# A change to a kernel

A Trainium2 kernel in raw Bass. Each change is traced through the code before it is run; then its result is given, and at the end why.

## The inputs

From the reference program:

~~~python
kernel_name = 'mk_seq_preln_d1_jaxref_r8_eccf03'
_drawn_inputs = setup_inputs
def setup_inputs(seed: int=0):
    np.random.seed(seed)
    _w = jnp.asarray
    def _L0_attn_setup():
        import jax, jax.numpy as jnp
        import numpy as np
        BATCH, SEQ, HIDDEN = (2, 512, 512)
        HEADS, HEAD_DIM, BLOCK = (32, 128, 32)
        LAYER_IDX, N_LAYERS = (1, 32)
        EPS = 1e-05
        def _decays():
            base = 1.0 / 2.0 ** (8.0 / HEADS)
            exponent = jnp.arange(HEADS, dtype=jnp.float32) + 1.0
            factor = 1.0 - LAYER_IDX / (N_LAYERS - 1 + 1e-05) + 1e-05
            slope = (base ** exponent * factor)[:, None, None]
            r = jnp.arange(BLOCK, dtype=jnp.float32) + 1.0
            q_decay = jnp.exp(-slope * r[:, None])
            k_decay = jnp.exp(-slope * (BLOCK - r)[:, None])
            diff = r[:, None] - r[None, :]
            diag = slope[None] * diff[None, None]
            diag = jnp.where(diag >= 0, -diag, -jnp.inf)
            diag_decay = jnp.exp(diag)
            block_decay = jnp.exp(-slope * BLOCK)
            return (q_decay, k_decay, diag_decay, block_decay)
        key = jax.random.key(seed)
        ks = jax.random.split(key, 5)
        s = 0.02
        return {'hidden_states': jax.random.normal(ks[0], (BATCH, SEQ, HIDDEN), jnp.float32), 'qkv_w': jax.random.normal(ks[1], (3 * HEADS * HEAD_DIM, HIDDEN), jnp.float32) * s, 'out_w': jax.random.normal(ks[2], (HIDDEN, HEADS * HEAD_DIM), jnp.float32) * s, 'gate_w': jax.random.normal(ks[3], (HEADS * HEAD_DIM, HIDDEN), jnp.float32) * s, 'norm_w': jnp.ones((HEADS * HEAD_DIM,), jnp.float32)}
    _L0_attn_in = _L0_attn_setup()
    def _L0_ffn_setup():
        import jax, jax.numpy as jnp
        import numpy as np
        TOP_K = 2
        key = jax.random.key(seed)
        k0, k1, k2 = jax.random.split(key, 3)
        B, S, D, H, E = (4, 256, 512, 512, 8)
        sc = 1.0 / np.sqrt(D).astype(np.float32)
        x = jax.random.normal(k0, (B, S, D), dtype=jnp.float32)
        W_gate = jax.random.normal(k1, (D, E), dtype=jnp.float32) * sc
        b_gate = jnp.zeros((E,), dtype=jnp.float32)
        W_e = jax.random.normal(k2, (E, D, H), dtype=jnp.float32) * sc
        b_e = jnp.zeros((E, H), dtype=jnp.float32)
        return {'x': x, 'W_gate': W_gate, 'b_gate': b_gate, 'W_e': W_e, 'b_e': b_e}
    _L0_ffn_in = _L0_ffn_setup()
    _d = {'L0_attn_hidden_states': _L0_attn_in['hidden_states'], 'L0_attn_qkv_w': _L0_attn_in['qkv_w'], 'L0_attn_out_w': _L0_attn_in['out_w'], 'L0_attn_gate_w': _L0_attn_in['gate_w'], 'L0_attn_norm_w': _L0_attn_in['norm_w'], 'L0_ffn_W_gate': _L0_ffn_in['W_gate'], 'L0_ffn_b_gate': _L0_ffn_in['b_gate'], 'L0_ffn_W_e': _L0_ffn_in['W_e'], 'L0_ffn_b_e': _L0_ffn_in['b_e']}
    _x0 = _d['L0_attn_hidden_states']
    _d['L0_attn_hidden_states'] = jax.random.normal(jax.random.fold_in(jax.random.key(seed), 1), (1, 1024, 512), dtype=_x0.dtype)
    del _x0
    return _d
def setup_inputs(seed=0):
    import zlib
    import numpy as np
    out = dict(_drawn_inputs(seed))
    spreads = {'L0_attn_norm_w': (1.0, 0.2), 'L0_ffn_b_gate': (0.0, 0.1), 'L0_ffn_b_e': (0.0, 0.1)}
    factors = {}
    for name, (base, spread) in spreads.items():
        noise = np.random.default_rng([zlib.crc32(name.encode()), seed]).standard_normal(out[name].shape)
        drawn = base * np.exp(spread * noise) if base else spread * noise
        out[name] = jnp.asarray(drawn.astype(out[name].dtype))
    for name, factor in factors.items():
        out[name] = (out[name] * factor).astype(out[name].dtype)
    return out
~~~

## The kernel

This version passes the check below. Parts that the changes do not touch are left out, as marked.

~~~python
from contextlib import ExitStack
import numpy as np
import concourse.bass as bass
from concourse import mybir
from concourse.alu_op_type import AluOpType as ALU
F32 = mybir.dt.float32
F32R = mybir.dt.float32r
BF16 = mybir.dt.bfloat16
I32 = mybir.dt.int32
ACT = mybir.ActivationFunctionType
AX_X = mybir.AxisListType.X
P = 128
TOKENS, HID = 1024, 512
HEADS, HD = 32, 128
EXPERTS, TOP_K = 8, 2
EPS = 1e-5
TILES = TOKENS // P
HC = HID // P
HALF = TOKENS // 2
WCOLS = 3 * HD + 2 * HD
V0 = 3 * HD
BANKS = 6
ORDER = [("q", 0), ("k", 0), ("q", 1), ("k", 1), ("g", 0), ("g", 1)]
COL = {"q": 0, "k": HD, "g": 2 * HD}
PIECES = BANKS * HC // TILES
MASK, QD, KD, BD, NW = 0, HD, 2 * HD, 2 * HD + 1, 2 * HD + 2
CCOLS = 2 * HD + 3
KVN = TILES - 1
LAST = HEADS + 2
FIRST = 4
ROW = HID + 4
IDC = HID
SLOT_TILES = (TOP_K * TOKENS + EXPERTS * (P - 1)) // P
AREA = TOKENS
DUMMY = EXPERTS * AREA // P
TRI = 0
KTH = TRI + EXPERTS * EXPERTS
FULL = KTH + TOP_K
SLOT = FULL + EXPERTS
ENDS = SLOT + SLOT_TILES
BASE = ENDS + EXPERTS * EXPERTS
UPPER = BASE + EXPERTS
RCOLS = UPPER + P
class Phase:
    def __init__(self, base, reg=None):
        self.base, self.reg, self.half = base, reg, base % 2
    def times(self, n, plus=0):
        c = n * self.base + plus
        return c if self.reg is None else self.reg * (2 * n) + c
    def pair(self, n, plus=0):
        c = n * (self.base // 2) + plus
        return c if self.reg is None else self.reg * n + c
    def flags(self):
        if self.reg is not None:
            return True, True, self.half == 1, True
        g = self.base
        return 1 <= g <= HEADS, g < HEADS, self.half == 1 and 3 <= g < HEADS, g >= 2
def need(eng, semaphore, value):
    if not isinstance(value, int) or value > 0:
        eng.wait_ge(semaphore, value)
def layer(nc, x, weights, experts, head_consts, w_gate, b_gate, b_exp, route_consts, out):
    with ExitStack() as ctx:
        def sb(name, shape, dt=F32):
            return ctx.enter_context(nc.sbuf_tensor(name, shape, dt))
        def here():
            return (nc.sbuf_base + 31) // 32 * 32
        def over(name, shape, place, dt=F32):
            return nc.alloc_sbuf_tensor_at(name, shape, dt, offset=place)
        def psum(name):
            return ctx.enter_context(nc.psum_tensor(name, [P, 512], F32))
        def sem(name):
            return ctx.enter_context(nc.semaphore(name))
        early = here()
# ... lines 74 to 81 left out
        qT1, kT1, gT1, qdT1 = (sb(n, [P, TOKENS]) for n in ("qT1", "kT1", "gT1", "qdT1"))
        at_rows = here()
        raw1 = sb("raw1", [P, HC, WCOLS])
        at_hi1 = here()
        wh1 = sb("wh1", [P, HC, WCOLS], F32R)
        at_lo1 = here()
        wl1 = sb("wl1", [P, HC, WCOLS], F32R)
        at_hi0 = here()
        gh = [sb(f"gh{j}", [P, TOKENS], F32R) for j in range(2)]
        at_lo0 = here()
        gl = [sb(f"gl{j}", [P, TOKENS], F32R) for j in range(2)]
        at_turned = here()
        v = sb("v", [P, TILES, 2 * HD])
        raw, wh, wl = [raw0, raw1], [wh0, wh1], [wl0, wl1]
        qT, kT, gT, qdT = [qT0, qT1], [kT0, kT1], [gT0, gT1], [qdT0, qdT1]
        at_x = here()
        xs = sb("xs", [P, TILES, HID])
        yacc = sb("yacc", [P, TILES, ROW])
        cst = [sb(f"cst{j}", [P, CCOLS]) for j in range(2)]
        kn_sb = sb("kn", [P, HD])
        pm_sb = sb("pm", [P, P])
        kv = [sb(f"kv{j}", [P, HD]) for j in range(2)]
        sq = [sb(f"sq{j}", [P, HALF]) for j in range(2)]
        gt = [sb(f"gt{j}", [P, HALF]) for j in range(2)]
        sqacc = sb("sqacc", [P, TOKENS])
        ident = sb("ident", [P, P])
        ones = sb("ones", [P, 2])
        stats = sb("stats", [P, TILES, 6])
        mv = sb("mv", [P, TILES, 2])
        var = sb("var", [P, TILES])
# ... lines 112 to 117 left out
        blank = sb("blank", [P, ROW])
# ... lines 119 to 127 left out
        same = sb("same", [P, 2, EXPERTS, EXPERTS])
        rank = sb("rank", [P, 2, EXPERTS])
        pick = sb("pick", [P, 2, TOP_K, EXPERTS])
        spots = sb("spots", [P, 2, TOP_K])
        slots = sb("slots", [P, TILES, TOP_K], I32)
        full = sb("full", [P, EXPERTS, EXPERTS])
        count = sb("count", [P, EXPERTS])
        ends = sb("ends", [P, EXPERTS])
        past = sb("past", [P, SLOT_TILES, EXPERTS])
        which = sb("which", [P, SLOT_TILES])
        start = sb("start", [P, SLOT_TILES])
        slot_expert = sb("slot_expert", [P, SLOT_TILES], I32)
        slot_tile = sb("slot_tile", [P, SLOT_TILES], I32)
        we = over("we", [P, EXPERTS, HC * HID], early)
        gxh, gxl = ([over(f"{n}{j}", [P, HC, P], at_split + (2 * j + k) * 4 * HC * P, F32R) for j in range(2)]
                    for k, n in enumerate(("gxh", "gxl")))
        be = over("be", [P, EXPERTS, HID], at_bias)
        rows = [over(f"rows{j}", [P, ROW], at_rows + 4 * (HID + 8) * j) for j in range(4)]
        weh = [over(f"weh{j}", [P, HC, HID], at, F32R) for j, at in enumerate((at_hi0, at_hi1, at_x))]
        wel = [over(f"wel{j}", [P, HC, HID], at, F32R)
               for j, at in enumerate((at_lo0, at_lo1, at_x + 4 * HC * HID))]
        xT = [over(f"xT{j}", [P, HC, P], at_turned + 4 * HC * P * j) for j in range(2)]
        z, relu = gt, sq
        ps_proj = [psum(f"ps_proj{j}") for j in range(2)]
        ps_vo = psum("ps_vo")
        ps_t = psum("ps_t")
        ps_s = psum("ps_s")
        ps_kv = psum("ps_kv")
        ps_o = [psum(f"ps_o{j}") for j in range(2)]
        ps_out = [ps_vo, ps_proj[0], ps_proj[1], ps_kv]
        ps_lg = [ps_s, ps_kv]
        slots_at = nc.dram_tensor("slots_at", (DUMMY + 1, P, ROW), F32).ap()
        slot_rows = slots_at.rearrange("n p c -> (n p) c")
        x_in = [sem(f"x_in{t}") for t in range(TILES)]
        raw_in = [sem(f"raw_in{j}") for j in range(2)]
        cst_in = [sem(f"cst_in{j}") for j in range(2)]
        small_in = sem("small_in")
        blank_made = sem("blank_made")
        ids_made = sem("ids_made")
        blanked = sem("blanked")
        we_in = sem("we_in")
        be_in = sem("be_in")
        out_sent = sem("out_sent")
        ident_made = sem("ident_made")
        zeroed = sem("zeroed")
        yacc_zeroed = sem("yacc_zeroed")
# ... lines 174 to 202 left out
        x2_ready = sem("x2_ready")
# ... lines 204 to 211 left out
        slot_ready = sem("slot_ready")
        scattered = sem("scattered")
        total_done = sem("total_done")
        plan_ready = sem("plan_ready")
        rows_in = [sem(f"rows_in{j}") for j in range(4)]
        gt_turned = sem("gt_turned")
        gxh_ready = sem("gxh_ready")
        gxl_ready = sem("gxl_ready")
        weh_ready = sem("weh_ready")
        wel_ready = sem("wel_ready")
        wel_rest = sem("wel_rest")
        f_done = sem("f_done")
        z_ready = sem("z_ready")
        relu_ready = sem("relu_ready")
        f_added = sem("f_added")
        step = sem("step")
        block = ctx.enter_context(nc.Block())
        G1 = TILES // 2
        G2 = 2
        GROUPS = TILES // G2
        WLAST = LAST // 2
        TAIL = (HEADS - 1) * TILES
        PAIRED = (HEADS // 2 - 1) * TILES
        PRE = 2
        ps_y = [ps_vo, ps_proj[0], ps_proj[1]]
        def chunk_buffers(project, s):
            if project or s % 2 == 0 or s > 4:
                return ps_t, ps_s, kn_sb, pm_sb
            return ps_proj[0], ps_proj[1], kT[0][:, 0:HD], kT[0][:, HD:HD + P]
        def loop(engine):
            return nc.Fori(0, (HEADS - FIRST) // 2, engines=[engine], hint_back_edge=True)
        @block.sync
        def _(sp):
            for t in range(G1):
                sp.dma_start(xs[:, t, :], x[t * P:(t + 1) * P, :]).then_inc(x_in[t], 16)
            sp.dma_start(raw[0][:, :, :], weights[0]).then_inc(raw_in[0], 16)
            for t in range(G1, TILES):
                sp.dma_start(xs[:, t, :], x[t * P:(t + 1) * P, :]).then_inc(x_in[t], 16)
            sp.dma_start(raw[1][:, :, :], weights[1]).then_inc(raw_in[1], 16)
            sp.dma_start(bg[:, :], b_gate.broadcast_to([P, EXPERTS])).then_inc(small_in, 16)
            sp.dma_start(rc[:, :], route_consts).then_inc(small_in, 16)
            sp.dma_start(wg[:, :, :], w_gate).then_inc(small_in, 16)
            sp.wait_ge(blank_made, 2)
            def phase(g):
                attend, project, goes_out, before = g.flags()
                j = g.half
                if project:
                    if before:
                        need(sp, gl_ready, g.times(2, -2))
                    sp.dma_start(cst[j][:, :], head_consts[g.times(1)]).then_inc(cst_in[j], 16)
                    need(sp, w_lo[j], g.pair(HC, HC))
                    sp.dma_start(raw[j][:, :, :], weights[g.times(1, 2)]).then_inc(raw_in[j], 16)
                    for k in range(2):
                        sp.dma_start(slots_at[g.times(2, k)], blank[:, :]).then_inc(blanked, 16)
            for g in range(FIRST):
                phase(Phase(g))
            with loop(mybir.EngineType.SP) as r:
                phase(Phase(FIRST, r))
                phase(Phase(FIRST + 1, r))
            sp.dma_start(slots_at[DUMMY], blank[:, :]).then_inc(blanked, 16)
            sp.wait_ge(w_lo[0], HC * WLAST)
            sp.wait_ge(proj_done, BANKS * HEADS)
            sp.wait_ge(v_done, TILES * HEADS // 2)
            sp.wait_ge(s_done, TAIL)
            sp.wait_ge(qd_ready, 2 * (HEADS - 1))
            for e in range(EXPERTS):
                sp.dma_start(we[:, e, :], experts[e]).then_inc(we_in, 16)
            sp.wait_ge(s_done, TILES * HEADS)
            sp.wait_ge(o_done, 2 * HEADS)
            sp.wait_ge(gt_ready, 2 * HEADS)
            sp.dma_start(be[:, :, :].rearrange("p e h -> p (e h)"),
                         b_exp.broadcast_to([P, EXPERTS * HID])).then_inc(be_in, 16)
            for t in range(TILES):
                sp.wait_ge(x2_ready, t + 1)
                sp.dma_start(out[t * P:(t + 1) * P, :], xs[:, t, :]).then_inc(out_sent, 16)
            sp.wait_ge(plan_ready, 2)
            sp.wait_ge(scattered, 16 * TILES * TOP_K)
            for n in range(SLOT_TILES):
                at = nc.sync.value_load(slot_tile[0:1, n:n + 1], min_val=0, max_val=DUMMY)
                if n >= 4:
                    sp.wait_ge(f_added, 16 * (n - 3))
                sp.dma_start(rows[n % 4][:, :], slots_at[at]).then_inc(rows_in[n % 4], 16)
            sp.wait_ge(out_sent, 16 * TILES)
        @block.gpsimd
        def _(pool):
            nc.gpsimd.memset(ident[:, :], 0.0).then_inc(ident_made, 1)
            pool.wait_ge(ident_made, 1)
            nc.gpsimd.affine_select(out=ident[:, :], in_=ident[:, :], compare_op=ALU.not_equal, fill=1.0,
                                    base=0, pattern=[[-1, P]], channel_multiplier=1).then_inc(ident_made, 1)
            nc.gpsimd.memset(ones[:, :], 1.0).then_inc(zeroed, 1)
            nc.gpsimd.memset(sqacc[:, :], 0.0).then_inc(zeroed, 1)
            nc.gpsimd.memset(blank[:, :], 0.0).then_inc(blank_made, 1)
            pool.wait_ge(blank_made, 1)
            nc.gpsimd.iota(blank[:, IDC:IDC + 1].bitcast(I32), [[0, 1]], base=TOKENS,
                           channel_multiplier=1).then_inc(blank_made, 1)
            for c in range(HC):
                pool.wait_ge(w_hi[0], c + 1)
                nc.gpsimd.tensor_tensor(wl[0][:, c, :], raw[0][:, c, :], wh[0][:, c, :].bitcast(F32),
                                        ALU.subtract).then_inc(w_lo[0], 1)
            pool.wait_ge(zeroed, 2)
            pool.wait_ge(xt_done, TILES)
            nc.gpsimd.memset(yacc[:, :, :], 0.0).then_inc(yacc_zeroed, 1)
            pool.wait_ge(yacc_zeroed, 1)
            nc.gpsimd.iota(yacc[:, :, IDC].bitcast(I32), [[P, TILES]], base=0,
                           channel_multiplier=1).then_inc(ids_made, 1)
            pool.wait_ge(small_in, 3 * 16)
            nc.gpsimd.tensor_copy(upper[:, :], rc[:, UPPER:UPPER + P]).then_inc(bits_ready, 1)
            nc.gpsimd.tensor_copy(base[:, :], rc[:, BASE:BASE + EXPERTS]).then_inc(bits_ready, 1)
            nc.gpsimd.memset(every[:, :], 1.0).then_inc(bits_ready, 1)
            def add_squares(g, head, k):
                pool.wait_ge(sq_ready, g.times(2, 2 * head + k + 1))
                need(pool, sq_added, g.times(2, 2 * head + k))
                cols = slice(k * HALF, (k + 1) * HALF)
                nc.gpsimd.tensor_tensor(sqacc[:, cols], sqacc[:, cols], sq[k][:, :], ALU.add).then_inc(sq_added, 1)
            def phase(g):
                attend, project, goes_out, before = g.flags()
                j = g.half
                if before:
                    add_squares(g, -2, 1)
                if project:
                    pool.wait_ge(cst_in[j], g.pair(16, 16))
                    for k in range(2):
                        pool.wait_ge(proj_ready, g.times(BANKS, 2 * k + 1))
                        cols = slice(k * HALF, (k + 1) * HALF)
                        nc.gpsimd.tensor_tensor(
                            qdT[j][:, cols].rearrange("p (c i) -> p c i", i=P),
                            qT[j][:, cols].rearrange("p (c i) -> p c i", i=P),
                            cst[j][:, QD:QD + P].unsqueeze(1).broadcast_to([P, HALF // P, P]),
                            ALU.mult).then_inc(qd_ready, 1)
                if attend:
                    add_squares(g, -1, 0)
            for g in range(FIRST):
                phase(Phase(g))
            with loop(mybir.EngineType.Pool) as r:
                phase(Phase(FIRST, r))
                phase(Phase(FIRST + 1, r))
            for g in (HEADS, HEADS + 1):
                phase(Phase(g))
            for t in range(G1, TILES):
                pool.wait_ge(y_scaled, t - G1 + 1)
                nc.gpsimd.tensor_tensor(xs[:, t, :], xs[:, t, :], yacc[:, t, 0:HID], ALU.add).then_inc(y_based, 1)
            pool.wait_ge(ids_made, 1)
            pool.wait_ge(blanked, 16 * (DUMMY + 1))
            for t in range(TILES):
                pool.wait_ge(xn_ready, TILES + t + 1)
                pool.wait_ge(slot_ready, t // G2 + 1)
                for k in range(TOP_K):
                    nc.gpsimd.indirect_dma_start(
                        slot_rows, bass.IndirectOffsetOnAxis(ap=slots[:, t, k:k + 1], axis=0),
                        yacc[:, t, :], None).then_inc(scattered, 16)
            def rest_lo(n):
                e = nc.gpsimd.value_load(slot_expert[0:1, n:n + 1], min_val=0, max_val=EXPERTS - 1)
                pool.wait_ge(weh_ready, 2 * n + 2)
                if n >= 3:
                    pool.wait_ge(f_done, n - 2)
                nc.gpsimd.tensor_tensor(wel[n % 3][:, HC - 1, :], we[:, e, (HC - 1) * HID:HC * HID],
                                        weh[n % 3][:, HC - 1, :].bitcast(F32), ALU.subtract).then_inc(wel_rest, 1)
            pool.wait_ge(plan_ready, 2)
            rest_lo(0)
            rest_lo(1)
            for n in range(SLOT_TILES):
                if n + 2 < SLOT_TILES:
                    rest_lo(n + 2)
                pool.wait_ge(relu_ready, n + 1)
                pool.wait_ge(rows_in[n % 4], 16 * (n // 4 + 1))
                if n == 0:
                    pool.wait_ge(out_sent, 16 * TILES)
                else:
                    pool.wait_ge(f_added, 16 * n)
                nc.gpsimd.indirect_dma_start(
                    out, bass.IndirectOffsetOnAxis(ap=rows[n % 4][:, IDC:IDC + 1].bitcast(I32), axis=0),
                    relu[n % 2][:, :], None, compute_op=ALU.add).then_inc(f_added, 16)
            pool.wait_ge(f_added, 16 * SLOT_TILES)
        @block.scalar
        def _(act):
            def roots(cols, count):
                act.wait_ge(var_ready, count)
                nc.scalar.activation(root[:, cols], var[:, cols], ACT.Sqrt).then_inc(root_ready, 1)
            def x_hi(n):
                t = n % TILES
                act.wait_ge(xt_done, n + 1)
                nc.scalar.activation(xh[:, :, t * P:(t + 1) * P],
                                     ps_o[n % 2][:, :].rearrange("p (c i) -> p c i", i=P),
                                     ACT.Copy).then_inc(xh_ready, 1)
            def w_hi_chunk(j, c, cols=WCOLS):
                nc.scalar.activation(wh[j][:, c, 0:cols], raw[j][:, c, 0:cols], ACT.Copy).then_inc(w_hi[j], 1)
# ... lines 398 to 401 left out
                def squares(head, k):
                    act.wait_ge(o_done, g.times(2, 2 * head + k + 1))
                    need(act, sq_added, g.times(2, 2 * head + k - 1))
                    nc.scalar.activation(sq[k][:, :], ps_o[k][:, :], ACT.Square).then_inc(sq_ready, 1)
                def gated_hi(head, k):
                    m = (j + head) % 2
                    act.wait_ge(gt_ready, g.times(2, 2 * head + k + 1))
                    nc.scalar.activation(gh[m][:, k * HALF:(k + 1) * HALF], gt[k][:, :], ACT.Copy,
                                         scale=cst[m][:, NW:NW + 1]).then_inc(gh_ready, 1)
# ... lines 411 to 480 left out
            def scale_y(t):
                act.wait_ge(rs_ready, 2)
                nc.scalar.activation(yacc[:, t, 0:HID], yacc[:, t, 0:HID], ACT.Copy,
                                     scale=rs[:, t:t + 1]).then_inc(y_scaled, 1)
            def x2_root(m):
                roots(slice(m * G2, (m + 1) * G2), PRE + 2 + m + (m > 0))
            def x2_norm(m):
                act.wait_ge(norm_ready, m + 1)
                for t in range(m * G2, (m + 1) * G2):
                    nc.scalar.activation(yacc[:, t, 0:HID], xs[:, t, :], ACT.Identity, bias=negm[:, t:t + 1],
                                         scale=rstd[:, t:t + 1]).then_inc(xn_ready, 1)
            def turned(t):
                act.wait_ge(xt_done, TILES + t + 1)
                if t >= 2:
                    act.wait_ge(logit_done, t - 1)
                nc.scalar.activation(xT[t % 2][:, :, :], ps_o[t % 2][:, :].rearrange("p (c i) -> p c i", i=P),
                                     ACT.Copy).then_inc(xT_ready, 1)
            def expert_hi(n):
                e = nc.scalar.value_load(slot_expert[0:1, n:n + 1], min_val=0, max_val=EXPERTS - 1)
                if n >= 3:
                    act.wait_ge(f_done, n - 2)
                if n == 2:
                    act.wait_ge(out_sent, 16 * TILES)
                for k in range(2):
                    cols = slice(k * 2 * HID, (k + 1) * 2 * HID)
                    nc.scalar.activation(weh[n % 3][:, 2 * k:2 * k + 2, :].rearrange("p c h -> p (c h)"),
                                         we[:, e, cols], ACT.Copy).then_inc(weh_ready, 1)
            def gathered_hi(n):
                act.wait_ge(gt_turned, n + 1)
                if n >= 2:
                    act.wait_ge(f_done, n - 1)
                nc.scalar.activation(gxh[n % 2][:, :, :], ps_o[n % 2][:, :].rearrange("p (c i) -> p c i", i=P),
                                     ACT.Copy).then_inc(gxh_ready, 1)
            def weigh(n):
                act.wait_ge(z_ready, n + 1)
                if n >= 2:
                    act.wait_ge(f_added, 16 * (n - 1))
                nc.scalar.activation(relu[n % 2][:, :], z[n % 2][:, :], ACT.Relu,
                                     scale=1.0 / TOP_K).then_inc(relu_ready, 1)
            x2_root(0)
            roots(slice(G1, TILES), PRE + 3)
            x2_norm(0)
            turned(0)
            turned(1)
            scale_y(G1)
            scale_y(G1 + 1)
            x2_root(1)
            x2_norm(1)
            turned(2)
# ... lines 530 to 532 left out
            for m in range(2, GROUPS):
# ... lines 534 to 536 left out
                turned(2 * m + 1)
            act.wait_ge(plan_ready, 2)
            act.wait_ge(we_in, 16 * EXPERTS)
            act.wait_ge(y_done, PAIRED + TILES)
# ... lines 541 to 550 left out
        def _(dve):
            links = [0]
            def link(ins):
                links[0] += 1
                ins.then_inc(step, 1)
                dve.wait_ge(step, links[0])
            def inverse_root(cols, count, dst):
                dve.wait_ge(root_ready, count)
                link(nc.vector.reciprocal(inv[:, cols], root[:, cols]))
                link(nc.vector.tensor_tensor(tmp[:, cols], inv[:, cols], inv[:, cols], ALU.mult))
                link(nc.vector.tensor_tensor(tmp[:, cols], tmp[:, cols], var[:, cols], ALU.mult))
                link(nc.vector.tensor_scalar(tmp[:, cols], tmp[:, cols], -0.5, 1.5, ALU.mult, ALU.add))
                link(nc.vector.tensor_tensor(dst[:, cols], inv[:, cols], tmp[:, cols], ALU.mult))
            def norm_stats(t):
                link(nc.vector.bn_stats(stats[:, t, :], xs[:, t, :]))
                link(nc.vector.bn_aggr(mv[:, t, :], stats[:, t, :]))
            def variances(cols):
                nc.vector.tensor_scalar(var[:, cols], mv[:, cols, 1], EPS, None, ALU.add).then_inc(var_ready, 1)
            def normalise(cols, count):
                inverse_root(cols, count, rstd)
                for t in range(cols.start, cols.stop):
                    nc.vector.tensor_scalar(yacc[:, t, 0:HID], xs[:, t, :], mv[:, t, 0:1], rstd[:, t:t + 1],
                                            ALU.subtract, ALU.mult).then_inc(xn_ready, 1)
            def x_lo(n):
                t = n % TILES
                dve.wait_ge(xh_ready, n + 1)
                cols = slice(t * P, (t + 1) * P)
                nc.vector.tensor_tensor(xl[:, :, cols], ps_o[n % 2][:, :].rearrange("p (c i) -> p c i", i=P),
                                        xh[:, :, cols].bitcast(F32), ALU.subtract).then_inc(xl_ready, 1)
            def w_lo_chunk(j, c, count, cols=WCOLS):
                dve.wait_ge(w_hi[j], count)
                nc.vector.tensor_tensor(wl[j][:, c, 0:cols], raw[j][:, c, 0:cols],
                                        wh[j][:, c, 0:cols].bitcast(F32), ALU.subtract).then_inc(w_lo[j], 1)
            def phase(g):
                attend, project, goes_out, before = g.flags()
                j = g.half
                prev = 1 - j
                def gated(head, k):
                    m = (j + head) % 2
                    dve.wait_ge(sq_ready, g.times(2, 2 * head + k + 1))
                    dve.wait_ge(proj_ready, g.times(BANKS, BANKS * head + 5 + k))
                    nc.vector.scalar_tensor_tensor(gt[k][:, :], gT[m][:, k * HALF:(k + 1) * HALF], 1.0,
                                                   ps_o[k][:, :], ALU.add, ALU.mult).then_inc(gt_ready, 1)
                def gated_lo(head, k):
                    m = (j + head) % 2
                    cols = slice(k * HALF, (k + 1) * HALF)
                    dve.wait_ge(gh_ready, g.times(2, 2 * head + k + 1))
                    nc.vector.scalar_tensor_tensor(gl[m][:, cols], gt[k][:, :], cst[m][:, NW:NW + 1],
                                                   gh[m][:, cols].bitcast(F32),
                                                   ALU.mult, ALU.subtract).then_inc(gl_ready, 1)
                def add_y(t):
                    if g.reg is None and g.base == 3 and t == 0:
                        dve.wait_ge(yacc_zeroed, 1)
                    dve.wait_ge(y_done, g.pair(TILES, t + 1 - TILES))
                    nc.vector.tensor_tensor(yacc[:, t, 0:HID], yacc[:, t, 0:HID], ps_vo[:, :], ALU.add).then_inc(y_added, 1)
                for s in range(TILES):
                    if attend:
                        if s == 0:
                            dve.wait_ge(cst_in[prev], g.pair(16, 16 * j))
                        dve.wait_ge(s_done, g.times(TILES, s + 1 - TILES))
                        _, pss, _, pm = chunk_buffers(project, s)
                        nc.vector.tensor_tensor(pm[:, :], pss[:, 0:P], cst[prev][:, MASK:MASK + P],
                                                ALU.mult).then_inc(pm_ready, 1)
                    if goes_out and s >= 1:
                        add_y(s - 1)
                    if before and s == 0:
                        gated(-2, 1)
                    if attend and s == 4:
                        gated(-1, 0)
                    if before and s == 1:
                        gated_lo(-2, 1)
                    if attend and s == 5:
                        gated_lo(-1, 0)
                    if attend and s < KVN:
                        dve.wait_ge(kv_done, g.times(KVN, s + 1 - KVN))
                        if s == 0:
                            nc.vector.tensor_copy(kv[1][:, :], ps_kv[:, 0:HD]).then_inc(kv_ready, 1)
                        else:
                            dve.wait_ge(kv_ready, g.times(KVN, s - KVN))
                            nc.vector.scalar_tensor_tensor(kv[(s + 1) % 2][:, :], kv[s % 2][:, :],
                                                           cst[prev][:, BD:BD + 1], ps_kv[:, 0:HD],
                                                           ALU.mult, ALU.add).then_inc(kv_ready, 1)
                    if g.reg is None and g.base == HEADS and s == 1:
                        dve.wait_ge(w_hi[1], HC * (WLAST - 1) + 1)
                        nc.vector.tensor_tensor(wl[1][:, :, V0:], raw[1][:, :, V0:], wh[1][:, :, V0:].bitcast(F32),
                                                ALU.subtract).then_inc(w_lo[1], 1)
                    elif s % 2 == 1 and (g.reg is not None or g.base + 1 < HEADS):
                        c = s // 2
                        w_lo_chunk(prev, c, g.pair(HC, c + 1 + HC * j))
                if goes_out:
                    add_y(TILES - 1)
# ... lines 642 to 660 left out
            def rms(k):
                cols = slice(k * G1, (k + 1) * G1)
                dve.wait_ge(rms_done, k + 1)
                nc.vector.tensor_scalar(var[:, cols], ps_o[k][:, 0:2 * G1:2], 1.0 / (HEADS * HD), EPS,
                                        ALU.mult, ALU.add).then_inc(var_ready, 1)
                inverse_root(cols, PRE + 1 + 2 * k, rs)
                nc.vector.tensor_scalar(rs[:, cols], rs[:, cols], 0.5, None, ALU.mult).then_inc(rs_ready, 1)
                dve.wait_ge(rs_ready, k + 1)
            def x2(t):
                dve.wait_ge(y_done, PAIRED + t + 1)
                if t >= G1:
                    dve.wait_ge(y_based, t - G1 + 1)
                nc.vector.scalar_tensor_tensor(xs[:, t, :], ps_y[t % 3][:, :], rs[:, t:t + 1], xs[:, t, :],
                                               ALU.mult, ALU.add).then_inc(x2_ready, 1)
                dve.wait_ge(x2_ready, t + 1)
            def group_x2(m):
                for t in range(m * G2, (m + 1) * G2):
                    x2(t)
                    norm_stats(t)
                variances(slice(m * G2, (m + 1) * G2))
            def group_norm(m):
                cols = slice(m * G2, (m + 1) * G2)
                inverse_root(cols, PRE + 2 + m + (m > 0), rstd)
                nc.vector.scalar_tensor_tensor(negm[:, cols], mv[:, cols, 0], -1.0, rstd[:, cols],
                                               ALU.mult, ALU.mult).then_inc(norm_ready, 1)
# ... lines 686 to 705 left out
            def place(m):
                pairs = [P, G2, TOP_K, EXPERTS]
                dve.wait_ge(place_done, G2 * (m + 1))
                spot = ps_t[:, 0:G2 * EXPERTS].rearrange("p (t e) -> p t e", t=G2).unsqueeze(2).broadcast_to(pairs)
                link(nc.vector.tensor_tensor(pick[:, :, :, :], pick[:, :, :, :], spot, ALU.mult))
                link(nc.vector.tensor_reduce(spots[:, :, :], pick[:, :, :, :], AX_X, ALU.add))
                nc.vector.tensor_copy(slots[:, m * G2:(m + 1) * G2, :], spots[:, :, :]).then_inc(slot_ready, 1)
            def plan():
                grid = [P, EXPERTS, EXPERTS]
# ... lines 715 to 718 left out
                upto = rc[:, ENDS:ENDS + EXPERTS * EXPERTS].rearrange("p (a b) -> p a b", a=EXPERTS)
                link(nc.vector.tensor_tensor(full[:, :, :], upto, count[:, :].unsqueeze(1).broadcast_to(grid), ALU.mult))
                link(nc.vector.tensor_reduce(ends[:, :], full[:, :, :], AX_X, ALU.add))
                wide = [P, SLOT_TILES, EXPERTS]
                numbers = rc[:, SLOT:SLOT + SLOT_TILES]
                link(nc.vector.tensor_tensor(past[:, :, :], ends[:, :].unsqueeze(1).broadcast_to(wide),
                                             numbers.unsqueeze(2).broadcast_to(wide), ALU.is_le))
                link(nc.vector.tensor_reduce(which[:, :], past[:, :, :], AX_X, ALU.add))
                nc.vector.tensor_scalar(slot_expert[:, :], which[:, :], float(EXPERTS - 1), None,
                                        ALU.min).then_inc(plan_ready, 1)
                link(nc.vector.tensor_tensor(past[:, :, :], past[:, :, :], count[:, :].unsqueeze(1).broadcast_to(wide), ALU.mult))
                link(nc.vector.tensor_reduce(start[:, :], past[:, :, :], AX_X, ALU.add))
                link(nc.vector.scalar_tensor_tensor(which[:, :], which[:, :], float(AREA // P), numbers, ALU.mult, ALU.add))
                link(nc.vector.tensor_tensor(start[:, :], which[:, :], start[:, :], ALU.subtract))
                nc.vector.tensor_scalar(slot_tile[:, :], start[:, :], float(DUMMY), None, ALU.min).then_inc(plan_ready, 1)
            def expert_lo(n):
                e = nc.vector.value_load(slot_expert[0:1, n:n + 1], min_val=0, max_val=EXPERTS - 1)
                if n >= 3:
                    dve.wait_ge(f_done, n - 2)
                for c0, c1 in ((0, 2), (2, 3)):
                    dve.wait_ge(weh_ready, 2 * n + 1 + c0 // 2)
                    nc.vector.tensor_tensor(wel[n % 3][:, c0:c1, :].rearrange("p c h -> p (c h)"),
                                            we[:, e, c0 * HID:c1 * HID],
                                            weh[n % 3][:, c0:c1, :].rearrange("p c h -> p (c h)").bitcast(F32),
                                            ALU.subtract).then_inc(wel_ready, 1)
                return e
            def gathered_lo(n):
                dve.wait_ge(gxh_ready, n + 1)
                if n >= 2:
                    dve.wait_ge(f_done, n - 1)
                nc.vector.tensor_tensor(gxl[n % 2][:, :, :], ps_o[n % 2][:, :].rearrange("p (c i) -> p c i", i=P),
                                        gxh[n % 2][:, :, :].bitcast(F32), ALU.subtract).then_inc(gxl_ready, 1)
            def add_bias(n, e):
                dve.wait_ge(f_done, n + 1)
                if n >= 2:
                    dve.wait_ge(relu_ready, n - 1)
                nc.vector.tensor_tensor(z[n % 2][:, :], ps_out[n % 4][:, :], be[:, e, :], ALU.add).then_inc(z_ready, 1)
            phase(Phase(HEADS))
            rms(0)
# ... lines 758 to 775 left out
            plan()
            dve.wait_ge(plan_ready, 2)
            dve.wait_ge(we_in, 16 * EXPERTS)
            dve.wait_ge(be_in, 16)
            held = [expert_lo(0), expert_lo(1)]
            gathered_lo(0)
            for n in range(SLOT_TILES):
                if n + 2 < SLOT_TILES:
                    held.append(expert_lo(n + 2))
                if n + 1 < SLOT_TILES:
                    gathered_lo(n + 1)
                add_bias(n, held[n])
        @block.tensor
        def _(pe):
            def three(ps, stat, mov, first, last):
                nc.tensor.matmul(ps, stat[0], mov[1], start=first, stop=False)
                nc.tensor.matmul(ps, stat[0], mov[0], start=False, stop=False)
                return nc.tensor.matmul(ps, stat[1], mov[0], start=False, stop=last)
            def transpose_x(n):
                t = n % TILES
                pe.wait_ge(xn_ready, n + 1)
                if n >= 2:
                    pe.wait_ge(xl_ready, n - 1)
                for c in range(HC):
                    last = nc.tensor.transpose(ps_o[n % 2][:, c * P:(c + 1) * P],
                                               yacc[:, t, c * P:(c + 1) * P], ident[:, :])
                last.then_inc(xt_done, 1)
            def phase(g):
# ... lines 804 to 806 left out
                def scores(s):
                    pst, pss = chunk_buffers(True, s)[0:2]
                    cols = slice(s * P, (s + 1) * P)
                    used = s - TILES
                    need(pe, kn_ready, g.times(TILES, used))
                    nc.tensor.transpose(pst[:, 0:HD], kT[prev][:, cols], ident[:, :]).then_inc(t_done, 1)
                    need(pe, pm_ready, g.times(TILES, used))
                    nc.tensor.matmul(pss[:, 0:P], kT[prev][:, cols], qT[prev][:, cols],
                                     start=True, stop=True).then_inc(s_done, 1)
                for s in range(TILES):
# ... lines 817 to 825 left out
                    if project:
                        for n in range(PIECES * s, PIECES * (s + 1)):
                            b, c = n // HC, n % HC
                            what, th = ORDER[b]
                            if g.reg is None and g.base == 0 and c == 0 and b in (0, 2):
                                pe.wait_ge(xl_ready, G1 if b == 0 else TILES)
                            if b == 0:
                                pe.wait_ge(w_lo[j], g.pair(HC, c + 1))
# ... lines 834 to 927 left out
            def base_tile(t):
                if t == 0:
                    pe.wait_ge(y_added, PAIRED)
                if t == 1:
                    pe.wait_ge(kn_ready, TAIL + 4)
                if t == 2:
                    pe.wait_ge(pm_ready, TAIL + 4)
                if t >= 3:
                    pe.wait_ge(x2_ready, t - 2)
                nc.tensor.matmul(ps_y[t % 3][:, :], ident[:, :], yacc[:, t, 0:HID], start=True, stop=False)
            def out_tile(t):
# ... lines 939 to 942 left out
                if t >= G1:
                    pe.wait_ge(x2_ready, t - 2)
                tile = slice(t * P, (t + 1) * P)
                w = slice(V0, V0 + 2 * HD)
# ... lines 947 to 952 left out
            def rms(k):
                pe.wait_ge(zeroed, 2)
                pe.wait_ge(gt_ready, 2 * HEADS - 1 + k)
                pe.wait_ge(sq_added, 2 * HEADS - 1 + k)
                for i in range(G1):
                    t = k * G1 + i
                    last = nc.tensor.matmul(ps_o[k][:, 2 * i:2 * i + 2], sqacc[:, t * P:(t + 1) * P], ones[:, :],
                                            start=True, stop=True)
                last.then_inc(rms_done, 1)
            def turn_x2(t):
                pe.wait_ge(xn_ready, TILES + t + 1)
                if t < 2:
                    pe.wait_ge(rs_ready, t + 1)
                else:
                    pe.wait_ge(xT_ready, t - 1)
                for c in range(HC):
                    last = nc.tensor.transpose(ps_o[t % 2][:, c * P:(c + 1) * P],
                                               yacc[:, t, c * P:(c + 1) * P], ident[:, :])
                last.then_inc(xt_done, 1)
# ... lines 972 to 999 left out
            def totals():
                pe.wait_ge(sel_ready, GROUPS)
                for u in range(TILES):
                    last = nc.tensor.matmul(ps_s[:, 0:EXPERTS], every[:, :], sel[:, u, :],
                                            start=u == 0, stop=u == TILES - 1)
                last.then_inc(total_done, 1)
            def turn_rows(n):
                pe.wait_ge(rows_in[n % 4], 16 * (n // 4 + 1))
                if n >= 2:
                    pe.wait_ge(gxl_ready, n - 1)
                else:
                    pe.wait_ge(xT_ready, TILES)
                for c in range(HC):
                    last = nc.tensor.transpose(ps_o[n % 2][:, c * P:(c + 1) * P],
                                               rows[n % 4][:, c * P:(c + 1) * P], ident[:, :])
                last.then_inc(gt_turned, 1)
            def expert_tile(n):
                pe.wait_ge(gxl_ready, n + 1)
                if n == 0:
                    pe.wait_ge(x2_ready, TILES)
                    pe.wait_ge(sel_ready, GROUPS)
                if n >= 4:
                    pe.wait_ge(z_ready, n - 3)
                for c in range(HC):
                    if c in (0, 2):
                        pe.wait_ge(wel_ready, 2 * n + 1 + c // 2)
                    if c == HC - 1:
                        pe.wait_ge(wel_rest, n + 1)
# ... lines 1028 to 1101 left out
def route_constants():
    c = np.zeros((P, RCOLS), np.float32)
    c[:, TRI:KTH] = np.tril(np.ones((EXPERTS, EXPERTS)), -1).reshape(-1)
    c[:, KTH:FULL] = np.arange(TOP_K)
    c[:, FULL:SLOT] = P * np.arange(EXPERTS)
    c[:, SLOT:ENDS] = np.arange(SLOT_TILES)
    c[:, ENDS:BASE] = np.tril(np.ones((EXPERTS, EXPERTS))).reshape(-1)
    c[0, BASE:UPPER] = AREA * np.arange(EXPERTS)
    c[:, UPPER:] = np.triu(np.ones((P, P)), 1)
    return c
def kernel(**inputs):
# ... lines 1113 to 1116 left out
    def transposed(w):
        return w.T.reshape(HC, P, -1).transpose(1, 0, 2)
# ... lines 1119 to 1122 left out
    for g in range(LAST):
# ... lines 1124 to 1130 left out
        if g % 2 == 1 and g >= 3:
            for m in range(2):
                h = g - 3 + m
                w = out_w[:, h * HD:(h + 1) * HD].T
                weights[g, :, 2 * m:2 * m + 2, V0:V0 + 2 * HD] = w.reshape(HD, 2, 2 * HD)
    experts = a["ffn_W_e"].reshape(EXPERTS, HC, P, HID).transpose(0, 2, 1, 3).reshape(EXPERTS, P, HC * HID)
    w_gate = a["ffn_W_gate"].reshape(HC, P, EXPERTS).transpose(1, 0, 2)
    norm_w = a["attn_norm_w"].reshape(HEADS, HD, 1)
    consts = np.concatenate([head_constants(), norm_w], axis=2)
    arrays = {
        "x": x, "weights": weights, "experts": experts, "head_consts": consts,
        "w_gate": w_gate, "b_gate": a["ffn_b_gate"].reshape(1, EXPERTS),
        "b_exp": a["ffn_b_e"].reshape(1, EXPERTS * HID),
        "route_consts": route_constants(),
    }
    arrays = {k: np.ascontiguousarray(val) for k, val in arrays.items()}
    nc = bacc.Bacc("TRN2", target_bir_lowering=False, num_devices=1)
    aps = [nc.dram_tensor(k, val.shape, F32, kind="ExternalInput").ap() for k, val in arrays.items()]
    out = nc.dram_tensor("out", (TOKENS + P, HID), F32, kind="ExternalOutput").ap()
    layer(nc, *aps, out)
    r = run_bass_kernel_spmd(nc, [arrays], core_ids=[0])
    return r.results[0]["out"][0:TOKENS].reshape(1, TOKENS, HID)
~~~

## The check

Each version is built for the chip and then run in the instruction-level simulator with its race detector on. The run must end, and the outputs must be finite and agree with the reference within bounds. A version can fail by a data race, a semaphore race, a deadlock, NaN or inf, wrong values, a read of memory that it has not written, or a refusal by the build. The simulator fills memory that was never written with NaN and refuses most reads of bytes that still belong to an earlier tile.

## Change 1, to the kernel above

~~~diff
--- before.py
+++ after.py
@@ -94,8 +94,8 @@
         v = sb("v", [P, TILES, 2 * HD])
         raw, wh, wl = [raw0, raw1], [wh0, wh1], [wl0, wl1]
         qT, kT, gT, qdT = [qT0, qT1], [kT0, kT1], [gT0, gT1], [qdT0, qdT1]
-        at_x = here()
         xs = sb("xs", [P, TILES, HID])
+        at_turn = here()
         yacc = sb("yacc", [P, TILES, ROW])
         cst = [sb(f"cst{j}", [P, CCOLS]) for j in range(2)]
         kn_sb = sb("kn", [P, HD])
@@ -143,11 +143,12 @@
                     for k, n in enumerate(("gxh", "gxl")))
         be = over("be", [P, EXPERTS, HID], at_bias)
         rows = [over(f"rows{j}", [P, ROW], at_rows + 4 * (HID + 8) * j) for j in range(4)]
-        weh = [over(f"weh{j}", [P, HC, HID], at, F32R) for j, at in enumerate((at_hi0, at_hi1, at_x))]
+        weh = [over(f"weh{j}", [P, HC, HID], at, F32R) for j, at in enumerate((at_hi0, at_hi1, at_turn))]
         wel = [over(f"wel{j}", [P, HC, HID], at, F32R)
-               for j, at in enumerate((at_lo0, at_lo1, at_x + 4 * HC * HID))]
+               for j, at in enumerate((at_lo0, at_lo1, at_turn + 4 * HC * HID))]
         xT = [over(f"xT{j}", [P, HC, P], at_turned + 4 * HC * P * j) for j in range(2)]
         z, relu = gt, sq
+        both = [over(f"both{t}", [P, TOP_K, HID], early + 4 * TOP_K * HID * t) for t in range(TILES)]
         ps_proj = [psum(f"ps_proj{j}") for j in range(2)]
         ps_vo = psum("ps_vo")
         ps_t = psum("ps_t")
@@ -158,6 +159,8 @@
         ps_lg = [ps_s, ps_kv]
         slots_at = nc.dram_tensor("slots_at", (DUMMY + 1, P, ROW), F32).ap()
         slot_rows = slots_at.rearrange("n p c -> (n p) c")
+        y_at = nc.dram_tensor("y_at", (DUMMY + 1, P, HID), F32).ap()
+        y_rows = y_at.rearrange("n p c -> (n p) c")
         x_in = [sem(f"x_in{t}") for t in range(TILES)]
         raw_in = [sem(f"raw_in{j}") for j in range(2)]
         cst_in = [sem(f"cst_in{j}") for j in range(2)]
@@ -224,6 +227,8 @@
         z_ready = sem("z_ready")
         relu_ready = sem("relu_ready")
         f_added = sem("f_added")
+        y_sent = [sem(f"y_sent{j}") for j in range(2)]
+        both_in = [sem(f"both_in{t}") for t in range(TILES)]
         step = sem("step")
         block = ctx.enter_context(nc.Block())
         G1 = TILES // 2
@@ -281,16 +286,24 @@
             sp.wait_ge(gt_ready, 2 * HEADS)
             sp.dma_start(be[:, :, :].rearrange("p e h -> p (e h)"),
                          b_exp.broadcast_to([P, EXPERTS * HID])).then_inc(be_in, 16)
-            for t in range(TILES):
-                sp.wait_ge(x2_ready, t + 1)
-                sp.dma_start(out[t * P:(t + 1) * P, :], xs[:, t, :]).then_inc(out_sent, 16)
             sp.wait_ge(plan_ready, 2)
             sp.wait_ge(scattered, 16 * TILES * TOP_K)
+            places = []
+            def fetch(n):
+                places.append(nc.sync.value_load(slot_tile[0:1, n:n + 1], min_val=0, max_val=DUMMY))
+                if n >= 4:
+                    sp.wait_ge(gt_turned, n - 3)
+                sp.dma_start(rows[n % 4][:, 0:HID], slots_at[places[n]][:, 0:HID]).then_inc(rows_in[n % 4], 16)
+            for n in range(4):
+                fetch(n)
             for n in range(SLOT_TILES):
-                at = nc.sync.value_load(slot_tile[0:1, n:n + 1], min_val=0, max_val=DUMMY)
-                if n >= 4:
-                    sp.wait_ge(f_added, 16 * (n - 3))
-                sp.dma_start(rows[n % 4][:, :], slots_at[at]).then_inc(rows_in[n % 4], 16)
+                sp.wait_ge(relu_ready, n + 1)
+                sp.dma_start(y_at[places[n]], relu[n % 2][:, :]).then_inc(y_sent[n % 2], 16)
+                if n + 4 < SLOT_TILES:
+                    fetch(n + 4)
+            for t in range(TILES):
+                sp.wait_ge(f_added, TOP_K * (t + 1))
+                sp.dma_start(out[t * P:(t + 1) * P, :], xs[:, t, :]).then_inc(out_sent, 16)
             sp.wait_ge(out_sent, 16 * TILES)
         @block.gpsimd
         def _(pool):
@@ -372,16 +385,14 @@
             for n in range(SLOT_TILES):
                 if n + 2 < SLOT_TILES:
                     rest_lo(n + 2)
-                pool.wait_ge(relu_ready, n + 1)
-                pool.wait_ge(rows_in[n % 4], 16 * (n // 4 + 1))
-                if n == 0:
-                    pool.wait_ge(out_sent, 16 * TILES)
-                else:
-                    pool.wait_ge(f_added, 16 * n)
-                nc.gpsimd.indirect_dma_start(
-                    out, bass.IndirectOffsetOnAxis(ap=rows[n % 4][:, IDC:IDC + 1].bitcast(I32), axis=0),
-                    relu[n % 2][:, :], None, compute_op=ALU.add).then_inc(f_added, 16)
-            pool.wait_ge(f_added, 16 * SLOT_TILES)
+            for k in range(2):
+                pool.wait_ge(y_sent[k], 16 * ((SLOT_TILES + 1 - k) // 2))
+            pool.wait_ge(wel_ready, 2 * SLOT_TILES)
+            for t in range(TILES):
+                for k in range(TOP_K):
+                    nc.gpsimd.indirect_dma_start(
+                        both[t][:, k, :], None, y_rows,
+                        bass.IndirectOffsetOnAxis(ap=slots[:, t, k:k + 1], axis=0)).then_inc(both_in[t], 16)
         @block.scalar
         def _(act):
             def roots(cols, count):
@@ -500,7 +511,7 @@
                 if n >= 3:
                     act.wait_ge(f_done, n - 2)
                 if n == 2:
-                    act.wait_ge(out_sent, 16 * TILES)
+                    act.wait_ge(scattered, 16 * TILES * TOP_K)
                 for k in range(2):
                     cols = slice(k * 2 * HID, (k + 1) * 2 * HID)
                     nc.scalar.activation(weh[n % 3][:, 2 * k:2 * k + 2, :].rearrange("p c h -> p (c h)"),
@@ -514,7 +525,7 @@
             def weigh(n):
                 act.wait_ge(z_ready, n + 1)
                 if n >= 2:
-                    act.wait_ge(f_added, 16 * (n - 1))
+                    act.wait_ge(y_sent[n % 2], 16 * (n // 2))
                 nc.scalar.activation(relu[n % 2][:, :], z[n % 2][:, :], ACT.Relu,
                                      scale=1.0 / TOP_K).then_inc(relu_ready, 1)
             x2_root(0)
@@ -785,6 +796,12 @@
                 if n + 1 < SLOT_TILES:
                     gathered_lo(n + 1)
                 add_bias(n, held[n])
+            for t in range(TILES):
+                dve.wait_ge(both_in[t], 16 * TOP_K)
+                for k in range(TOP_K):
+                    if k:
+                        dve.wait_ge(f_added, TOP_K * t + k)
+                    nc.vector.tensor_tensor(xs[:, t, :], xs[:, t, :], both[t][:, k, :], ALU.add).then_inc(f_added, 1)
         @block.tensor
         def _(pe):
             def three(ps, stat, mov, first, last):
@@ -1146,7 +1163,7 @@
     arrays = {k: np.ascontiguousarray(val) for k, val in arrays.items()}
     nc = bacc.Bacc("TRN2", target_bir_lowering=False, num_devices=1)
     aps = [nc.dram_tensor(k, val.shape, F32, kind="ExternalInput").ap() for k, val in arrays.items()]
-    out = nc.dram_tensor("out", (TOKENS + P, HID), F32, kind="ExternalOutput").ap()
+    out = nc.dram_tensor("out", (TOKENS, HID), F32, kind="ExternalOutput").ap()
     layer(nc, *aps, out)
     r = run_bass_kernel_spmd(nc, [arrays], core_ids=[0])
-    return r.results[0]["out"][0:TOKENS].reshape(1, TOKENS, HID)
+    return r.results[0]["out"].reshape(1, TOKENS, HID)
~~~

### Trace

1. Hunks in order.
- `at_x` goes and `at_turn` appears after `xs`, so `weh[2]`/`wel[2]` move from the bytes of `xs` to those of `yacc`.
- `both` is eight [P, 2, 512] views from `early`, over `we`.
- New DRAM tensor `y_at` has DUMMY+1 tiles; new semaphores are `y_sent[2]` and `both_in[8]`.
- SP drops the early `out` writes. It fetches `rows`, stores `relu` to `y_at`, and writes `out` last.
- Pool drops the accumulating scatter, waits, and gathers into `both`.
- Act waits on `scattered` in `expert_hi(2)` and on `y_sent` in `weigh`.
- DVE adds `both` into `xs` and increments `f_added` by 1.
- `out` shrinks to TOKENS rows.

2. Constants. SLOT_TILES = (2048 + 8·127)//128 = 3064//128 = 23. DUMMY = 8·1024/128 = 64, so `y_at` has tiles 0 to 64. Even tiles 0 to 22 number 12 and odd tiles 1 to 21 number 11.

3. Does the third expert buffer fit and is its place free? `weh[2]` and `wel[2]` take 8192 + 8192 = 16384 bytes; `yacc` takes 8·516·4 = 16512. The last readers of `yacc` are the 16 scatters and the `turn_x2` transposes. Act waits `scattered` ≥ 256, the sum of all 16 scatters, and its own `turned(7)` waited for `xt_done` 16. DVE writes `wel[2]` only after `weh_ready` 5, and Pool after 6, both downstream of that wait. The place is free by `act.wait_ge(scattered, 16 * TILES * TOP_K)`.

4. Can that wait hang? Pool issues the scatters before any `rest_lo`, needing `xn_ready`, `slot_ready` and `blanked`. None of these comes from `expert_hi`, so no cycle is visible here.

5. Removed waits on SP: the `x2_ready` loop is gone, so do the first `rows` writes still follow the reads of `raw1`? `scattered` 256 follows `xn_ready` 16, which follows all of `x2`, hence the output projections and the weight splits. Those writes also sit behind `plan_ready`.

6. Row fetching. Fetch 4 comes after `relu_ready` 1 and waits `gt_turned` 1; fetch 22 waits `gt_turned` 19, so tile 18 has left `rows[2]`. Each `rows_in[j]` gets its next increment only after PE consumed the previous one, so no two DMAs share a count in flight. Only columns 0:512 are loaded, and `turn_rows` reads only columns 0:512. The identity column's reader was removed. This part holds.

7. `relu` reuse. `weigh(2)` waits `y_sent[0]` ≥ 16, which store 0 gives. Store 2 cannot be issued before `relu_ready` 3, so it cannot contribute. `weigh(22)` waits 16·11, the eleven stores 0 to 20. The counts are exact, and the buffer is drained before it is overwritten.

8. Deadlock in the tile loop? Store n needs relu n, which needs store n-2. Fetch n+4 needs turn n, which needs fetch n, issued four steps earlier. `weigh` no longer waits on Pool, and `rest_lo` waits only on Act and `f_done`. The full PE and Act loops are left out, but no cycle appears in the printed waits.

9. Where do the 23 stores land? `sp.dma_start(y_at[places[n]], relu[n % 2][:, :])` uses `slot_tile`, which `plan` ends with `min(start, DUMMY)`. For a tile past the last used one, `which` is 8, so `start` = 8·8 + n − (used tiles) ≥ 64 and the place is 64. All unused tiles therefore store to `y_at[64]`. Part of `plan` is left out, but the printed clamp and `past` product give this.

10. How many are unused? The used count is the sum over experts of ceil(c_e/128) with Σc_e = 2048. That is 16 plus the padding; average padding is near 8·64 = 512 rows, so about 20 used and tiles 20, 21 and 22 unused. Two or more unused tiles require a used count of at most 21, which is likely for these inputs but cannot be computed on paper.

11. Are stores to tile 64 ordered? Take n = 20, 21, 22. Store 22 needs relu 22, which waits `y_sent[0]` for store 20, so that pair is ordered. Store 21 needs relu 21, which waits `y_sent[1]` ≥ 16·10, meaning store 19. SP before store 21 waits `relu_ready` 22, and `fetch` is no longer called for n ≥ 19. Nothing waits for store 20. The Trainium skill's DMA page states that two DMAs, even on one queue and engine, may finish their writes out of order and that only the completion semaphore orders them. Stores 20 and 21 write the same 128 rows of DRAM with no order, and likewise 21 and 22. The rows are never gathered, so values would not show it; a race detector working on addresses can. The removed code had `pool.wait_ge(f_added, 16 * n)`, which serialised the accumulating scatters, and that wait went away.

12. The gather. Pool waits `y_sent[0]` ≥ 192 and `y_sent[1]` ≥ 176, all stores. A token's slot lies in a used tile, so each gathered row was written. The index tile `slots` was covered by the earlier `slot_ready` waits.

13. `both` spans 8·4096 = 32768 bytes, within the 65536 of `we`. DVE's reads end by `wel_ready` 46; Act's precede them through `weh_ready`. Pool's own last `rest_lo` precedes the final store through `wel_rest` 23, the matmul, `z` and `relu`. The bytes are free. `both_in[t]` is awaited at 32, the full sum of two DMAs.

14. The final adds. For t = 0, k = 1 waits `f_added` 1; for t = 7, 15. SP waits 2 up to 16, then stores `xs`. `xs` is no longer overlaid, holds x2, and gains both halves already scaled by 1/2. The value is right, and `out` has exactly 1024 written rows.

15. Weighing. Buffers, counts and arithmetic close. The one open place is adjacent stores to `y_at[DUMMY]`: a write after write that no wait orders whenever two or more tiles are unused. It is met before the gather. The remaining doubt is whether the detector treats one queue's DMAs as ordered, and the token counts. The forecast is a data race in DRAM, with a pass as the alternative.

Verdict before the run: it fails with a data race (chance of passing: 40 in 100).

### Result

The version failed with a data race.

~~~text
RaceCondition: Single-core race (core 0)
WRITE(y_at) without proper synchronization with prior op WRITE(y_at) that updates y_sent0 to 176, but this WRITE only waited on y_sent0 >= 160. Both are SDMA packets (numbered per (queue, engine) ring, over the whole run, in the order their producers registered them): prior is packets on HWDGE queue of SP (qSPDynamicHW) engines 0,1,2,3,4,5,6,7,8,9,10,11,12,13,14,15 (#194 on engine 0); current is packets on HWDGE queue of SP (qSPDynamicHW) engines 0,1,2,3,4,5,6,7,8,9,10,11,12,13,14,15 (#195 on engine 0): same ring (engine 0), but no packet from #194 up to (not including) #195 carries DMB or WB, [cut]
Prior Instruction I-676 :  SP DMACopy out=[dt.float32@y_at_set:R[SP_tmp_674][[512, 128], [1, 512]], R64[SP_bcreg1_lo:SP_bcreg1_hi]] in=[dt.float32@sq0_set:[[512, 128], [1, 512]], R64[SP_bcreg1_lo:SP_bcreg1_hi]] queue=qSPDynamicHW mode=Copy oob_is_err=True cce_op=AluOpType.bypass single_packet=False ant_dge_precooked=True  update:S[y_sent0]+=16
Current Instruction I-682 :  SP DMACopy out=[dt.float32@y_at_set:R[SP_tmp_680][[512, 128], [1, 512]], R64[SP_bcreg1_lo:SP_bcreg1_hi]] in=[dt.float32@sq1_set:[[512, 128], [1, 512]], R64[SP_bcreg1_lo:SP_bcreg1_hi]] queue=qSPDynamicHW mode=Copy oob_is_err=True cce_op=AluOpType.bypass single_packet=False ant_dge_precooked=True  update:S[y_sent1]+=16
~~~

## Trying a fix

Step 11 found this fault. I-676 is store 20 (`sq0`, the eleventh increment of `y_sent0`, 176); I-682 is store 21 (`sq1`). The 160 is store 18's count. The message is cut after "DMB or WB". SP must await store n-1 before issuing store n.

~~~diff
--- before.py
+++ after.py
@@ -299,4 +299,6 @@
             for n in range(SLOT_TILES):
                 sp.wait_ge(relu_ready, n + 1)
+                if n >= 1:
+                    sp.wait_ge(y_sent[(n - 1) % 2], 16 * ((n - 1) // 2 + 1))
                 sp.dma_start(y_at[places[n]], relu[n % 2][:, :]).then_inc(y_sent[n % 2], 16)
                 if n + 4 < SLOT_TILES:
~~~

Store 21 now waits for `y_sent[0]` at 176, and store 22 for `y_sent[1]` at 176, so the shared tile 64 has one write in flight. Each awaited store was issued earlier by SP and needs nothing later, so no cycle arises, and the next increment of that semaphore follows the wait. The remaining risk is a hidden fault in the gathers or final adds, which the first run did not reach; their counts and places close. Chance of passing: 87 in 100.

The patched version passed the check.

The run confirms that completion waits between adjacent stores remove the reported race and that nothing later fails the check; the patched version was not run on a chip. The patch cures the fault but adds more order than needed. "SP must await store n-1 before issuing store n" holds only where both tiles are unused, which can happen only for n of 17 or more, since at least 16 tiles are used. The waits at n = 1 to 16 only give up the overlap of adjacent stores.

## Why change 1 failed

A DMA that writes bytes which an earlier DMA also writes needs an order that shows the earlier one complete, such as a wait on its completion semaphore; by the Trainium skill's DMA page, one queue does not supply that order. Before the change, `pool.wait_ge(f_added, 16 * n)` serialised the accumulating output DMAs.

By the same page nothing orders the two writes on a chip either, but by the code the result is unharmed: no token's slot lies in tile 64, and `y_at` is not returned. Not run on a chip.

The trace in hindsight. The forecast before the first run was right. Steps 9 and 11 decided it, and both hold. Steps 9 and 10 leaned on the partly omitted `plan` and on an estimate of about 20 used tiles. A first report at stores 20 and 21 makes 20 used tiles likely. Step 15's doubt about one queue is settled: a later write is not ordered after an earlier write on the same ring. That the first report is not an earlier pair also suggests that the detector compares actual addresses. The pass of the patched version agrees with steps 8 and 12 to 14: no deadlock, and no fault in the gathers or the final adds.

To carry over. When an accumulating, serialised output DMA becomes plain stores at computed places, check whether padding tiles are clamped to one address, and whether each store that may share an address with an earlier one is issued only after a wait on that earlier store's completion semaphore, and not merely after the wait that frees its own alternating buffer.
